# A change to a kernel

A Trainium2 kernel in raw Bass. Each change is traced through the code before it is run; then its result is given, and at the end why.

## The inputs

From the reference program:

~~~python
kernel_name = 'mk_adj_ffn_d4_adj_r2_8b2232'
~~~

The reference program's inputs, by name, type and shape:

~~~text
x: float32 [64, 128, 128]
adj: float32 [64, 128, 128]
L0_gnn_W_rel: float32 [128, 128]
L0_gnn_b_rel: float32 [128]
L0_gnn_W_root: float32 [128, 128]
L0_gnn_ln_gamma: float32 [128]
L0_gnn_ln_beta: float32 [128]
L0_ffn_U_i: float32 [128, 128]
L0_ffn_V_i: float32 [128, 128]
L0_ffn_b_i: float32 [128]
L0_ffn_U_f: float32 [128, 128]
L0_ffn_V_f: float32 [128, 128]
L0_ffn_b_f: float32 [128]
L0_ffn_U_c: float32 [128, 128]
L0_ffn_V_c: float32 [128, 128]
L0_ffn_b_c: float32 [128]
L0_ffn_U_o: float32 [128, 128]
L0_ffn_V_o: float32 [128, 128]
L0_ffn_b_o: float32 [128]
L1_gnn_weight: float32 [256, 128]
L1_gnn_bias: float32 [128]
L1_ffn_Wr: float32 [128, 8]
L1_ffn_br: float32 [8]
L1_ffn_W1: float32 [8, 128, 256]
L1_ffn_b1: float32 [8, 256]
L1_ffn_W2: float32 [8, 256, 128]
L1_ffn_b2: float32 [8, 128]
L1_ffn_gamma: float32 [128]
L1_ffn_beta: float32 [128]
L2_gnn_Wq: float32 [128, 128]
L2_gnn_Wk: float32 [128, 128]
L2_gnn_Wv: float32 [128, 128]
L2_gnn_Wo: float32 [128, 128]
L2_gnn_bo: float32 [128]
L2_ffn_Wr: float32 [128, 8]
L2_ffn_W1s: float32 [128, 512]
L2_ffn_b1s: float32 [512]
L2_ffn_W2s: float32 [512, 128]
L2_ffn_b2s: float32 [128]
L2_ffn_W1p: float32 [8, 128, 512]
L2_ffn_b1p: float32 [8, 512]
L2_ffn_W2p: float32 [8, 512, 128]
L2_ffn_b2p: float32 [8, 128]
L3_gnn_weight: float32 [128, 128]
L3_gnn_bias: float32 [128]
L3_ffn_router_w: float32 [32, 128]
L3_ffn_router_b: float32 [32]
L3_ffn_W1: float32 [32, 128, 32]
L3_ffn_b1: float32 [32, 32]
L3_ffn_W2: float32 [32, 32, 128]
L3_ffn_b2: float32 [32, 128]
~~~

## The kernel

This version passes the check below. Parts that the changes do not touch are left out, as marked.

~~~python
import concourse.bass as bass
from concourse import mybir
from contextlib import ExitStack
FP32 = mybir.dt.float32
INT32 = mybir.dt.int32
UINT32 = mybir.dt.uint32
ALU = mybir.AluOpType
ACT = mybir.ActivationFunctionType
AX = mybir.AxisListType
P = 128
B, T, H = 64, 128, 128
G = 4
NG = B // G
GW = G * T
# ... lines 15 to 19 left out
HEADS = 8
HD = H // HEADS
HP = 32
HC = P // HP
NC = HEADS // HC
# ... lines 25 to 32 left out
def pipelined(eng, n, parts):
    depth = max(lag for lag, _ in parts)
    first = depth + 2 + depth % 2
    def one(j):
        for lag, emit in parts:
            if 0 <= j - lag < n:
                emit(j - lag, (j - lag) % 2, (j - lag) // 2)
    for j in range(first):
        one(j)
    with eng.Fori(first // 2, n // 2) as half:
        for u in range(2):
            for lag, emit in parts:
                emit(2 * half + (u - lag), (u - lag) % 2, half + (u - lag) // 2)
    for j in range(n, n + depth):
        one(j)
# ... lines 48 to 53 left out
def unrolled(n, parts):
    in_turn(n, [(lag, lambda i, emit=emit: emit(i, i % 2, i // 2)) for lag, emit in parts])
def reused(eng, sem, i, lag, per=1):
    if isinstance(i, int) and i < lag:
        return
    eng.wait_ge(sem, (i - (lag - 1)) * per)
def program(nc, a, out):
    ctx = ExitStack()
    with ctx:
        def sb(name, shape, dt=FP32):
            return ctx.enter_context(nc.sbuf_tensor(name, shape, dt))
# ... lines 65 to 68 left out
        def lb(name, shape, dt=FP32):
            return layers[0].enter_context(nc.sbuf_tensor(name, shape, dt))
# ... lines 71 to 76 left out
        def sems(phase, names):
            release()
            held.extend(nc.alloc_semaphore(name=f"{phase}_{n}") for n in names.split())
            return type("Signals", (), dict(zip(names.split(), held)))
        X = sb("X", [P, B * H])
# ... lines 82 to 84 left out
        EXP = sb("EXP", [P, 6144])
        BANKS = ctx.enter_context(nc.psum_tensor("BANKS", [P, 8, 512], FP32))
        PS = [BANKS[:, k, :] for k in range(8)]
        ident = sb("ident", [P, P])
        ones = sb("ones", [P, P])
# ... lines 90 to 101 left out
        WC = sb("WC", [P, 2, GW])
        WD = sb("WD", [P, 2, GW])
# ... lines 104 to 108 left out
        def cols(t, i, w=GW, at=0, n=None):
            n = w if n is None else n
            return t[:, i * w + at:i * w + at + n] if isinstance(i, int) else t[:, bass.ds(i * w + at, n)]
        def tile(t, k):
            return t[:, k * T:(k + 1) * T]
# ... lines 114 to 120 left out
        setup = type("Signals", (), {n: ctx.enter_context(nc.semaphore("setup_" + n)) for n in ("zero", "const", "load")})
# ... lines 122 to 149 left out
        with nc.Block() as block:
            @block.gpsimd
            def _(pool):
                pool.memset(ident[:], 0.0).then_inc(s.zero, 1)
# ... lines 154 to 157 left out
                pool.wait_ge(s.zero, 1)
# ... lines 159 to 169 left out
        s = sems("l0", "in0 in1 adjT_ps adjT raw mv var rstd t1 t2 t3 t3b t4 r2 xn x1 h_ps hT hw_ps hw conv relu back x2 "
# ... lines 171 to 175 left out
        with nc.Block() as block:
            @block.sync
            def _(sp):
                def load(i, par, half):
# ... lines 180 to 182 left out
                    sp.dma_start(cols(X, i).rearrange("p (b j) -> p b j", b=G), dgroup(x_v, i)).then_inc(sin, 16)
                pipelined(sp, NG, [(0, load)])
            @block.vector
            def _(v):
# ... lines 187 to 189 left out
                def norm(i, par, half):
# ... lines 191 to 195 left out
                    v.tensor_tensor(cols(X, i), cols(X, i), WC[:, par], ALU.add).then_inc(s.x1, 1)
                def add(i, par, half):
                    v.wait_ge(s.back, i + 1)
                    v.wait_ge(s.x1, i + 1)
                    v.tensor_tensor(cols(X, i), cols(X, i), PS[4], ALU.add).then_inc(s.x2, 1)
# ... lines 201 to 261 left out
            def _(act):
                def adjT(i, par, half):
                    act.wait_ge(s.adjT_ps, i + 1)
                    act.copy(cols(AT, i), PS[0]).then_inc(s.adjT, 1)
# ... lines 266 to 269 left out
                def hw(i, par, half):
                    act.wait_ge(s.hw_ps, i + 1)
                    act.copy(WC2[:, par], PS[2]).then_inc(s.hw, 1)
                def relu(i, par, half):
                    act.wait_ge(s.conv, i + 1)
                    reused(act, s.back, i, 2)
                    act.activation(WD[:, par], PS[3], ACT.Relu, bias=W["b0"][:]).then_inc(s.relu, 1)
                def xT(i, par, half):
                    act.wait_ge(s.x_ps, i + 1)
                    dst = FEAT_v[:, G * i:G * i + G, :] if isinstance(i, int) else FEAT_v[:, bass.ds(i * G, G), :]
                    act.copy(dst, PS[5].rearrange("p (b t) -> p b t", b=G)).then_inc(s.xT, 1)
# ... lines 281 to 283 left out
        s = sems("rnn", "zero x_even x_odd g i o gt it ot hc ig c ct h w")
# ... lines 285 to 296 left out
        with nc.Block() as block:
# ... lines 298 to 304 left out
            def _(pool):
                pool.memset(HS[:, 0:B], 0.0).then_inc(s.zero, 1)
                pool.memset(cell[:, 1, :], 0.0).then_inc(s.zero, 1)
            @block.tensor
            def _(pe):
# ... lines 310 to 315 left out
                def turn(j, par, prefetch):
                    for u in range(STEPS):
                        step = j * STEPS + u
                        pe.wait_ge(s.h if step else s.zero, step if step else 2)
                        for gate_at, (gate, sem) in enumerate(zip("ico", (s.i, s.g, s.o))):
                            pe.matmul(PS[2 * gate_at + par][:, u * B:(u + 1) * B], wr["V" + gate][:],
                                      cols(HS, j, STEPS * B, u * B, B), start=False, stop=True,
# ... lines 323 to 325 left out
                        for _ in range(2 if prefetch and u < 6 else 3):
                            pe.matmul(PS[7][:, 0:half], ident[:], cols(FEAT, j, STEPS * B, 0, half), start=True, stop=True)
# ... lines 328 to 334 left out
            def _(act):
                def turn(j, par):
                    for u in range(STEPS):
                        step, sp_ = j * STEPS + u, u % 2
                        for at, (gate, made, done, f) in enumerate((("i", s.i, s.it, ACT.Sigmoid), ("c", s.g, s.gt, ACT.Tanh),
                                                                    ("o", s.o, s.ot, ACT.Sigmoid))):
                            act.wait_ge(made, step + 1)
                            act.activation(gates[:, at, sp_, :], PS[2 * at + par][:, u * B:(u + 1) * B], f,
# ... lines 343 to 349 left out
            def _(v):
                def turn(j, par):
                    for u in range(STEPS):
# ... lines 353 to 355 left out
                        v.tensor_tensor(hc[:, q, :], cols(HS, j, STEPS * B, u * B, B), cell[:, 1 - q, :],
# ... lines 357 to 363 left out
                        v.wait_ge(s.ot, step + 1)
                        v.wait_ge(s.ct, step + 1)
                        v.tensor_tensor(cols(HS, j, STEPS * B, (u + 1) * B, B), gates[:, 2, q, :], tanhc[:, q, :],
                                        ALU.mult).then_inc(s.h, 1)
                v.wait_ge(s.zero, 2)
# ... lines 369 to 371 left out
        s = sems("l1", "w in0 in1 sum inv inv2 adjn adjT_ps adjT h h_ps x1 raw mv var rstd xn x_ps xT xw_ps xw conv relu back x2 "
# ... lines 373 to 379 left out
        with nc.Block() as block:
            @block.sync
            def _(sp):
# ... lines 383 to 389 left out
                pipelined(sp, NG, [(0, load)])
            @block.gpsimd
            def _(pool):
                def hidden(i, par, half):
                    reused(pool, s.h_ps, i, 2)
                    src = HS_v[:, G * i:G * i + G, :] if isinstance(i, int) else HS_v[:, bass.ds(i * G, G), :]
# ... lines 396 to 400 left out
                pipelined(pool, NG, [(0, hidden), (1, dev), (3, dev2)])
            @block.vector
            def _(v):
                def rows(i, par, half):
                    v.wait_ge((s.in0, s.in1)[par], 16 * half + 16)
                    v.reduce_sum(ROWS[:, par, 0, :], STAGE[:, par].rearrange("p (b j) -> p b j", b=G), AX.X).then_inc(s.sum, 1)
                    v.wait_ge(s.sum, i + 1)
                    v.tensor_scalar(ROWS[:, par, 1, :], ROWS[:, par, 0, :], DENOM_EPS, None, ALU.add).then_inc(s.inv, 1)
                    v.wait_ge(s.inv, i + 1)
                    v.reciprocal(ROWS[:, par, 0, :], ROWS[:, par, 1, :]).then_inc(s.inv2, 1)
# ... lines 411 to 415 left out
                def add(i, par, half):
                    v.wait_ge(s.h_ps, i + 1)
                    v.tensor_tensor(cols(X, i), cols(X, i), PS[0], ALU.add).then_inc(s.x1, 1)
                    wait_apart(v, s.x1, i + 1)
# ... lines 420 to 424 left out
                def add2(i, par, half):
                    v.wait_ge(s.back, i + 1)
                    v.tensor_tensor(cols(X, i), cols(X, i), PS[5], ALU.add).then_inc(s.x2, 1)
# ... lines 428 to 433 left out
                pipelined(v, NG, [(4, norm2), (2, norm), (1, add), (3, add2), (1, rows)])
            @block.tensor
            def _(pe):
                def hidden(i, par, half):
                    pe.wait_ge(s.h, i + 1)
                    reused(pe, s.x1, i, 1)
# ... lines 440 to 454 left out
                def conv(i, par, half):
# ... lines 456 to 459 left out
                    for k in range(G):
                        last = pe.matmul(tile(PS[4], k), tile(WC[:, par], k), tile(WC2[:, par], k),
                                         start=False, stop=True, skip_group_check=True)
                    last.then_inc(s.conv, 1)
                def back(i, par, half):
                    pe.wait_ge(s.relu, i + 1)
                    reused(pe, s.x2, i, 1)
                    transpose4(pe, PS[5], WD[:, par], s.back)
# ... lines 468 to 472 left out
                pipelined(pe, NG, [(3, conv), (2, xT), (0, hidden), (3, back), (2, adjT), (2, project), (4, feat)])
            @block.scalar
            def _(act):
                def adjT(i, par, half):
                    act.wait_ge(s.adjT_ps, i + 1)
                    reused(act, s.conv, i, 2)
                    act.copy(WC2[:, par], PS[1]).then_inc(s.adjT, 1)
                def xT(i, par, half):
                    act.wait_ge(s.x_ps, i + 1)
                    reused(act, s.conv, i, 2)
                    act.copy(WB[:, par], PS[2]).then_inc(s.xT, 1)
                def xw(i, par, half):
                    act.wait_ge(s.xw_ps, i + 1)
                    reused(act, s.conv, i, 2)
                    act.copy(WC[:, par], PS[3]).then_inc(s.xw, 1)
                def relu(i, par, half):
                    act.wait_ge(s.conv, i + 1)
                    reused(act, s.back, i, 2)
                    act.activation(WD[:, par], PS[4], ACT.Relu, bias=b1g[:]).then_inc(s.relu, 1)
                def feat(i, par, half):
                    act.wait_ge(s.y_ps, i + 1)
                    for k in range(G):
                        last = act.activation(cols(FEAT, i, GW, k * T, T), tile(PS[6], k), ACT.Copy,
                                              accum_out=cols(XM, i, G, k, 1))
                    last.then_inc(s.feat, 1)
                act.wait_ge(s.w, 3 * 16)
                pipelined(act, NG, [(3, relu), (2, xT), (2, adjT), (2, xw), (4, feat)])
        s = sems("route", "w br lg m nm e sm rs rw ld l1 l2 scl sc m2 nm2 e2 sm2 rs2 rw2 top idx d ed den w1 w2 idf "
# ... lines 501 to 517 left out
        W2_1 = EXP[:, 0:E1 * F1].rearrange("p (c d) -> p c d", d=H)
# ... lines 519 to 522 left out
        with nc.Block() as block:
# ... lines 524 to 537 left out
            def _(pe):
# ... lines 539 to 541 left out
                pe.matmul(PS[1][0:B, 0:E1], ones[0:B, 0:B], R[:, 4, :], start=True, stop=True).then_inc(s.ld, 1)
                pe.wait_ge(s.wd, 1)
                pe.transpose(PS[2][0:E1, 0:B], R[:, 14, :], ident[0:B, 0:B]).then_inc(s.wdT, 1)
                pe.wait_ge(s.diag2, 1)
                pe.matmul(PS[3][:, 0:4 * B], ones[0:B, :], DIAG[:].rearrange("p a b k -> p (a b k)"),
# ... lines 547 to 554 left out
            def _(act):
                act.wait_ge(s.nm, 1)
                act.activation(R[:, 2, :], R[:, 0, :], ACT.Exp, bias=c1[:, 0:1], accum_out=c1[:, 1:2]).then_inc(s.e, 1)
                act.wait_ge(s.nm2, 1)
                act.activation(R[:, 8, :], R[:, 6, :], ACT.Exp, bias=c1[:, 2:3], accum_out=c1[:, 3:4]).then_inc(s.e2, 1)
                act.wait_ge(s.d, 1)
                act.activation(R[:, 11, 1:2], R[:, 11, 0:1], ACT.Exp).then_inc(s.ed, 1)
            @block.vector
            def _(v):
# ... lines 564 to 567 left out
                v.tensor_reduce(c1[:, 0:1], R[:, 0, :], AX.X, ALU.max, negate=True).then_inc(s.nm, 1)
                v.wait_ge(s.e, 1)
                v.reciprocal(R[:, 3, 0:1], c1[:, 1:2]).then_inc(s.rs, 1)
# ... lines 571 to 575 left out
                v.reciprocal(R[:, 7, :], R[:, 5, :]).then_inc(s.l2, 1)
# ... lines 577 to 581 left out
                v.tensor_reduce(c1[:, 2:3], R[:, 6, :], AX.X, ALU.max, negate=True).then_inc(s.nm2, 1)
                v.wait_ge(s.e2, 1)
                v.reciprocal(R[:, 3, 1:2], c1[:, 3:4]).then_inc(s.rs2, 1)
# ... lines 585 to 587 left out
                v.max(R[:, 12, :], R[:, 10, :]).then_inc(s.top, 1)
                v.wait_ge(s.top, 1)
# ... lines 590 to 596 left out
                v.reciprocal(R[:, 13, 0:1], R[:, 11, 2:3]).then_inc(s.w1, 1)
# ... lines 598 to 606 left out
                for k in range(2):
                    v.tensor_scalar(DIAG[:, 0, :, k], ident[0:B, 0:B], R[:, 13, k:k + 1], None, ALU.mult).then_inc(s.diag, 1)
                    last = v.tensor_scalar(DIAG[:, 1, :, k], ident[0:B, 0:B], IDXF[:, k:k + 1], None, ALU.mult)
# ... lines 610 to 618 left out
                v.reciprocal(RW0[:], WBC[:].rearrange("p (b k) -> p b k", k=2)[:, :, 0])
# ... lines 620 to 623 left out
        s = sems("ex1", "w0 w1 w2 w3 h_ps gelu y_ps fb bet m1 z raw mv var rstd n x1")
        R_W1 = 4
        s_w = (s.w0, s.w1, s.w2, s.w3)
        W1S = EXP[:, E1 * F1:E1 * F1 + R_W1 * 2 * F1].rearrange("p (a k f) -> p a k f", a=R_W1, k=2)
        HB, FB, M1, D1 = WF, WA, WB, WD
        Z1 = WC[:].rearrange("p a n -> p (a n)")[:, 0:4 * H].rearrange("p (a n) -> p a n", a=4)
        W2f = W2_1.rearrange("p c d -> p (c d)")
        with nc.Block() as block:
# ... lines 632 to 641 left out
            def _(pool):
                def biased(i):
                    reused(pool, s.y_ps, i, 2)
                    pool.tensor_scalar(FB[:, i % 2, 0:T], cols(FEAT, i, T), BM[:, i:i + 1], RW0[:, i:i + 1], ALU.add, ALU.mult
                                       ).then_inc(s.fb, 1)
                def beta(i):
                    if i % G == 0:
                        x = cols(X, i // G).rearrange("p (b h) -> p b h", b=G)
                        pool.tensor_tensor(x, x, bet[:].unsqueeze(1).to_broadcast([P, G, H]), ALU.add).then_inc(s.bet, 1)
# ... lines 651 to 659 left out
            def _(pe):
                def up(i):
                    pe.wait_ge(s_w[i % R_W1], 32 * (i // R_W1 + 1))
                    reused(pe, s.gelu, i, 2)
                    for k in range(2):
                        for c in range(C1):
                            last = pe.matmul(tile(PS[i % 2], k * C1 + c), W1S[:, i % R_W1, k, c * P:(c + 1) * P], cols(FEAT, i, T),
                                             start=True, stop=True)
                    last.then_inc(s.h_ps, 1)
                def down(i):
# ... lines 670 to 672 left out
                    pe.matmul(tile(bank, 0), FB[:, i % 2, 0:T], ident[:], start=True, stop=False)
# ... lines 674 to 698 left out
            def _(v):
                def mix(i):
                    par, bank = i % 2, PS[2 + i % 2]
                    v.wait_ge(s.m1, i + 1)
                    v.scalar_tensor_tensor(Z1[:, i % 4, :], tile(bank, 1), WBC[:, 2 * i + 1:2 * i + 2], M1[:, par, 0:H], ALU.mult, ALU.add
                                           ).then_inc(s.z, 1)
                def stats(i):
                    v.wait_ge(s.z, i + 1)
                    v.bn_stats(STATSB[:, i % 2, 0, :], Z1[:, i % 4, :]).then_inc(s.raw, 1)
                def aggr(i):
                    wait_apart(v, s.raw, i + 1)
                    v.bn_aggr(MVB[:, i % 2, 0, :], STATSB[:, i % 2, 0, :]).then_inc(s.mv, 1)
                def norm(i):
                    v.scalar_tensor_tensor(D1[:, i % 2, 0:H], Z1[:, i % 4, :], MVB[:, i % 2, 0, 0:1], gam[:], ALU.subtract, ALU.mult
                                           ).then_inc(s.n, 1)
                def residual(i):
                    v.wait_ge(s.rstd, i + 1)
                    v.wait_ge(s.n, i + 1)
                    v.wait_ge(s.bet, i // G + 1)
                    v.scalar_tensor_tensor(cols(X, i, H), D1[:, i % 2, 0:H], RSB[:, i % 2, 1, 0:1], cols(X, i, H), ALU.mult, ALU.add
                                           ).then_inc(s.x1, 1)
                v.wait_ge(load_e1, 3 * 16)
                in_turn(B, [(2, aggr), (1, mix), (3, norm), (3, residual), (1, stats)])
        layer()
        s = sems("l2a", "w zero raw mv var rstd xn x_ps xT keep v_ps v x1 scaled")
# ... lines 724 to 751 stand in the diff
                    pool.wait_ge(s.xT, i + 1)
                    pool.tensor_copy(cols(FEAT, i), WB[:, par]).then_inc(s.keep, 1)
# ... lines 754 to 760 stand in the diff
                def stats(i, par, half):
                    statistics(v, i, par, STATS, MV, s.raw, s.mv)
                def norm(i, par, half):
# ... lines 764 to 770 stand in the diff
            def _(pe):
                def xT(i, par, half):
                    pe.wait_ge(s.xn, i + 1)
                    reused(pe, s.xT, i, 1)
                    transpose4(pe, PS[0], WA[:, par], s.x_ps)
                def values(i, par, half):
                    pe.wait_ge(s.xT, i + 1)
                    reused(pe, s.v, i, 1)
# ... lines 779 to 785 stand in the diff
                def xT(i, par, half):
                    act.wait_ge(s.x_ps, i + 1)
                    reused(act, s.keep, i, 2)
                    reused(act, s.v_ps, i, 2)
                    act.copy(WB[:, par], PS[0]).then_inc(s.xT, 1)
                def values(i, par, half):
# ... lines 792 to 815 stand in the diff
                    reused(pe, s.qk, i, 1)
                    for at, wt in enumerate((WqP, WkP)):
                        for c in range(NC):
                            last = pe.matmul(tile(PS[6], at * NC + c), wt[:, c * HC:(c + 1) * HC, :].rearrange("p h d -> p (h d)"),
                                             cols(FEAT, i, T), start=True, stop=True)
# ... lines 821 to 867 stand in the diff
                    act.wait_ge(s.qk_ps, i + 1)
                    reused(act, s.score, i, 2, 2)
                    act.copy(QKS[:, par], PS[6]).then_inc(s.qk, 1)
                def exps(i, par, half):
                    reused(act, s.pT, i, 2, 2)
                    for k in range(2):
# ... lines 874 to 883 stand in the diff
                    reused(v, s.ex, i, 2, 2)
# ... lines 885 to 891 stand in the diff
                    for k in range(2):
                        v.wait_ge(s.pT, 2 * i + k + 1)
                        adj = cols(AT, i, T).unsqueeze(1).to_broadcast([P, 4, T])
                        v.scalar_tensor_tensor(PTA[:, par, 4 * k * T:4 * (k + 1) * T].rearrange("p (n t) -> p n t", n=4),
                                               adj, ADJ_EPS, PS[4 + k].rearrange("p (n t) -> p n t", n=4),
# ... lines 897 to 910 stand in the diff
        wr2 = lb("wr2", [H, E2])
        LG = lb("LG", [P, 2, G, E2])
        TOP = lb("TOP", [P, 2, G, 8])
        IDX = lb("IDX", [P, 2, G, 8], UINT32)
        IDXG = lb("IDXG", [P, 2, G, 2])
        TH = lb("TH", [P, 2, 2, G])
        OH = lb("OH", [P, NG, G, 2, E2])
        PFA = lb("PFA", [P, NG, G, 2])
        MR = lb("MR", [P, 4, G, E2])
        MS = lb("MS", [P, E2])
        CAR = lb("CAR", [P, 4, E2])
        RB = lb("RB", [P, G, E2])
        PP = lb("PP", [P, G, 2, E2])
        EBASE = lb("EBASE", [P, G, E2])
        UPPER = lb("UPPER", [P, P])
        b1_2 = lb("b1_2", [P, C2])
        B1P = lb("B1P", [E2, F2])
        B2BC = lb("B2BC", [P, E2, H])
        B2SH = lb("B2SH", [P, H])
        ROW2 = H + 1
        R_SEND = 7
        s_sent = (s.sent0, s.sent1, s.sent2, s.sent3, s.sent4, s.sent5, s.sent6)
        OUTBOX = FEAT[:, 0:R_SEND * 2 * G * ROW2].rearrange("p (a n k w) -> p a n k w", a=R_SEND, n=2, k=G)
# ... lines 934 to 936 left out
        W1_sh, W2_sh = WC[:, 0], WC[:, 1].rearrange("p (c d) -> p c d", d=H)
        HSH = EXP[:, 0:2 * C2 * GW].rearrange("p (a n) -> p a n", a=2)
# ... lines 939 to 943 left out
        made2 = nc.dram_tensor("scratch_made2", (2 * B * T + 2 * E2 * P, H), FP32, kind="Internal").ap()
        load_sh = ctx.enter_context(nc.semaphore("load_sh"))
        load_e2 = ctx.enter_context(nc.semaphore("load_e2"))
        with nc.Block() as block:
# ... lines 948 to 963 left out
            def _(pool):
# ... lines 965 to 970 left out
                pool.affine_select(out=UPPER[:], in_=ones[:], compare_op=ALU.is_gt, fill=0.0, base=0,
# ... lines 972 to 986 left out
            def _(pe):
                def xT(i):
                    pe.wait_ge(s.xn, i + 1)
                    reused(pe, s.xT, i, 1)
                    for k in range(G):
                        last = pe.transpose(tile(PS[0], k), OUTBOX[:, i % R_SEND, 0, k, 0:H], ident[:])
# ... lines 993 to 1015 left out
                def rank(i):
# ... lines 1017 to 1022 left out
                    for k in range(G - 1):
                        rest = MR[:, i % 4, k, :].unsqueeze(1).to_broadcast([P, G - 1 - k, E2])
                        pe.matmul(PS[6][:, (k + 1) * E2:G * E2].rearrange("p (g e) -> p g e", e=E2), ones[:], rest,
                                  start=False, stop=False, skip_group_check=True)
                    before = CAR[:, i % 4, :].unsqueeze(1).to_broadcast([P, G, E2])
                    pe.matmul(dst.rearrange("p (g e) -> p g e", e=E2), ones[:], before,
# ... lines 1029 to 1033 left out
            def _(act):
                def xT(i):
# ... lines 1036 to 1038 left out
                    act.copy(WB[:, i % 2], PS[0]).then_inc(s.xT, 1)
                def twin(i):
                    act.wait_ge(s.xn, i + 1)
                    act.copy(OUTBOX[:, i % R_SEND, 1, :, 0:H], OUTBOX[:, i % R_SEND, 0, :, 0:H]).then_inc(s.twin, 1)
# ... lines 1043 to 1055 left out
            def _(v):
                def stats(i):
                    statistics(v, i, i % 2, STATS, MV, s.raw, s.mv)
                def norm(i):
                    slot, par = i % R_SEND, i % 2
                    v.wait_ge(s.rstd, i + 1)
                    if i >= R_SEND:
                        v.wait_ge(s_sent[slot], 2 * G * 16 * (i // R_SEND))
                    v.tensor_copy(OUTBOX_I[:, slot, :, :, H], IDS[:, :, G * i:G * i + G]).then_inc(s.ids, 1)
                    for k in range(G):
                        last = v.tensor_scalar(OUTBOX[:, slot, 0, k, 0:H], cols(X, G * i + k, H), MV[:, par, k, 0:1],
                                               RS[:, par, 1, k:k + 1], ALU.subtract, ALU.mult)
                    last.then_inc(s.xn, 1)
                def top(i):
# ... lines 1070 to 1075 left out
                    last.then_inc(s.top, 1)
                    wait_apart(v, s.top, i + 1)
# ... lines 1078 to 1082 left out
                def choice(i):
# ... lines 1084 to 1090 left out
                    v.tensor_tensor(OH[:, i], iota8[:].unsqueeze(1).unsqueeze(1).to_broadcast([P, G, 2, E2]),
                                    IDXG[:, par].unsqueeze(3).to_broadcast([P, G, 2, E2]), ALU.is_equal).then_inc(s.oh, 1)
# ... lines 1093 to 1096 left out
                    v.reduce_sum(MS[:], MR[:, ring].rearrange("p g e -> p e g"), AX.X).then_inc(s.ms, 1)
                    v.wait_ge(s.ms, i + 1)
                    v.tensor_tensor(CAR[:, (i + 1) % 4, :], CAR[:, ring, :], MS[:], ALU.add).then_inc(s.car, 1)
                def place(i):
# ... lines 1101 to 1104 left out
                    v.tensor_tensor(PP[:], OH[:, i], RB[:].unsqueeze(2).to_broadcast([P, G, 2, E2]), ALU.mult).then_inc(s.pp, 1)
                    v.wait_ge(s.pp, i + 1)
                    v.reduce_sum(PFA[:, i], PP[:], AX.X).then_inc(s.pf, 1)
                    v.wait_ge(s.pf, i + 1)
                    v.tensor_copy(POS[:, :, G * i:G * i + G].rearrange("p n g -> p g n"), PFA[:, i]).then_inc(s.pos, 1)
                def add(i):
                    v.wait_ge(s.y, i + 1)
                    v.tensor_tensor(cols(X, i), cols(X, i), PS[4 + i % 2], ALU.add).then_inc(s.add, 1)
                v.wait_ge(s.ctab, 4)
                in_turn(NG, [(1, norm), (0, stats), (3, top), (6, place), (4, choice), (4, add)])
        s = sems("ex2", "tot sh zr blank b0 ai bi nt tri cu ge sel prp prv dd row ex oneh bb bt b2 tab in0 in1 in2 in3 in4 in5 t_ps xT h_ps "
# ... lines 1116 to 1120 left out
        room = lambda at, n: EXP[:, at:at + n]
# ... lines 1122 to 1143 left out
        with nc.Block() as block:
# ... lines 1145 to 1179 left out
            def _(pe):
                pe.matmul(PS[7][:, 0:E2], ones[:], CAR[:, NG % 4, :], start=True, stop=True).then_inc(s.tot, 1)
# ... lines 1182 to 1186 left out
                def turn(t):
                    pe.wait_ge(s_in[t % R_IN], 16 * (t // R_IN + 1))
                    reused(pe, s.xT, t, 2)
                    pe.transpose(PS[t % 2][:, 0:P], XI[:, t % R_IN, 0:H], ident[:]).then_inc(s.t_ps, 1)
# ... lines 1191 to 1222 left out
            def _(v):
# ... lines 1224 to 1232 left out
                v.tensor_tensor(CUP[:], TRI[:], NTF[:].unsqueeze(1).to_broadcast([P, E2, E2]), ALU.mult).then_inc(s.cu, 1)
                v.wait_ge(s.cu, 1)
                v.reduce_sum(CUM[:], CUP[:], AX.X).then_inc(s.cu, 1)
                v.wait_ge(s.cu, 2)
                v.tensor_tensor(GE, TT.unsqueeze(2).to_broadcast([P, NT2, E2]), CUM[:].unsqueeze(1).to_broadcast([P, NT2, E2]),
                                ALU.is_ge).then_inc(s.ge, 1)
                v.wait_ge(s.ge, 1)
                v.reduce_sum(TOE, GE, AX.X).then_inc(s.sel, 1)
                v.tensor_tensor(PRP, GE, NTF[:].unsqueeze(1).to_broadcast([P, NT2, E2]), ALU.mult).then_inc(s.prp, 1)
                v.wait_ge(s.prp, 1)
                v.reduce_sum(PREV, PRP, AX.X).then_inc(s.prv, 1)
                v.wait_ge(s.sel, 1)
                v.tensor_scalar(EOF[:], TOE, float(E2 - 1), None, ALU.min).then_inc(s.ex, 1)
                v.wait_ge(s.prv, 1)
                v.tensor_tensor(DD, TT, PREV, ALU.subtract).then_inc(s.dd, 1)
                v.wait_ge(s.ex, 1)
                v.tensor_scalar(ONEH, EOF[:], PIDX[:, 0:1], None, ALU.is_equal).then_inc(s.oneh, 1)
                v.tensor_copy(EOFI[:], EOF[:]).then_inc(s.ex, 1)
# ... lines 1251 to 1254 left out
                v.wait_ge(s.ex, 2)
# ... lines 1256 to 1258 left out
                v.tensor_tensor(B2BC[:], B2BC[:], B2SH[:].unsqueeze(1).to_broadcast([P, E2, H]), ALU.add).then_inc(s.b2, 1)
# ... lines 1260 to 1276 left out
        s = sems("l3", "w raw mv var rstd xn x_ps xT sw_ps sw conv x1 raw2 mv2 var2 rstd2 nb xn2 ids twin f_ps f "
                       "lg_ps lg top idx idf hot ms car rk rb pp pf pos neg posw dw dws g1 ctab got0 got1 got2 half used blank "
                       "sent0 sent1 sent2 sent3 sent4 sent5 sent6")
        s_got = (s.got0, s.got1, s.got2)
        GOT = EXP[:, 0:3 * 2 * GW].rearrange("p (a n k) -> p a n k", a=3, n=2)
# ... lines 1282 to 1313 left out
        W1_3 = EXP[:, 3072:3072 + E3 * F3]
        load_e3 = ctx.enter_context(nc.semaphore("load_e3"))
        with nc.Block() as block:
            @block.sync
            def _(sp):
# ... lines 1319 to 1322 left out
                def fetch(i):
                    reused(sp, s.used, i, 3)
                    for n in range(2):
                        rows = made2[n * B * T + i * GW:n * B * T + (i + 1) * GW, :].rearrange("(k p) h -> p k h", k=G)
                        sp.dma_start(GOT[:, i % 3, n, :].rearrange("p (k h) -> p k h", k=G), rows).then_inc(s_got[i % 3], 16)
# ... lines 1328 to 1420 left out
            def _(act):
                def xT(i):
                    act.wait_ge(s.x_ps, i + 1)
                    reused(act, s.sw_ps, i, 2)
                    act.copy(WB[:, i % 2], PS[0]).then_inc(s.xT, 1)
                def support(i):
                    act.wait_ge(s.sw_ps, i + 1)
                    reused(act, s.conv, i, 2)
                    act.copy(WC2[:, i % 2], PS[1]).then_inc(s.sw, 1)
                def norm2(i):
                    slot, par = i % R_SEND3, i % 2
# ... lines 1432 to 1437 left out
                    act.copy(OUTBOX3[:, slot, :, 0:H], cols(X, i).rearrange("p (k h) -> p k h", k=G)).then_inc(s.twin, 1)
                def feat(i):
                    act.wait_ge(s.f_ps, i + 1)
                    reused(act, s.lg_ps, i, 2)
                    act.copy(WF[:, i % 2], PS[4]).then_inc(s.f, 1)
                in_turn(NG, [(1, xT), (1, support), (3, norm2), (3, feat)])
            @block.vector
            def _(v):
# ... lines 1446 to 1461 left out
                def add(i):
                    v.wait_ge(s.conv, i + 1)
                    v.scalar_tensor_tensor(cols(X, i), PS[2 + i % 2], 0.0, cols(X, i), ALU.max, ALU.add).then_inc(s.x1, 1)
                    wait_apart(v, s.x1, i + 1)
                    statistics(v, i, i % 2, STATSB, MVB, s.raw2, s.mv2)
                def shift(i):
                    slot, par = i % R_SEND3, i % 2
                    v.wait_ge(s.rstd2, i + 1)
                    if i >= R_SEND3:
                        v.wait_ge(s_sent3[slot], G * 16 * (i // R_SEND3))
                    v.tensor_copy(OUTBOX3_I[:, slot, :, H + 2], IDS3[:, G * i:G * i + G]).then_inc(s.ids, 1)
# ... lines 1473 to 1475 left out
                def top(i):
                    par = i % 2
                    v.wait_ge(s.lg_ps, i + 1)
                    v.tensor_tensor(LG3[:, par], PS[5][:, 0:G * E3].rearrange("p (g e) -> p g e", g=G),
                                    rb3[:].unsqueeze(1).to_broadcast([P, G, E3]), ALU.add).then_inc(s.lg, 1)
# ... lines 1481 to 1483 left out
                    last.then_inc(s.top, 1)
                    wait_apart(v, s.top, i + 1)
# ... lines 1486 to 1488 left out
                def choice(i):
# ... lines 1490 to 1494 left out
                    v.tensor_tensor(HOT[:, ring], iota32[:].unsqueeze(1).to_broadcast([P, G, E3]),
                                    IDXG3[:, par, :, 0].unsqueeze(2).to_broadcast([P, G, E3]), ALU.is_equal).then_inc(s.hot, 1)
                    v.wait_ge(s.hot, i + 1)
                    v.reduce_sum(MS3[:], HOT[:, ring].rearrange("p g e -> p e g"), AX.X).then_inc(s.ms, 1)
                    v.wait_ge(s.ms, i + 1)
                    v.tensor_tensor(CAR3[:, (i + 1) % 4, :], CAR3[:, ring, :], MS3[:], ALU.add).then_inc(s.car, 1)
                def place(i):
# ... lines 1502 to 1507 left out
                    v.reduce_sum(PF3[:, i % 2, :], PP3[:], AX.X).then_inc(s.pf, 1)
# ... lines 1509 to 1521 left out
        s = sems("ex3", "tot ai bi nt b0 tri cu zr blank ge sel prp prv ex dd row oh flip oneh tab bb bt xn t_ps xT h_ps h hT_ps hT y_ps y "
# ... lines 1523 to 1557 left out
        with nc.Block() as block:
# ... lines 1559 to 1597 left out
            def _(pe):
                pe.matmul(PS[7][:, 0:E3], ones[:], CAR3[:, NG % 4, :], start=True, stop=True).then_inc(s.tot, 1)
# ... lines 1600 to 1604 left out
                pe.transpose(PS[5][0:1, 256:256 + NT3], ROWF3[0:NT3, :], ident[0:NT3, 0:NT3]).then_inc(s.flip, 1)
# ... lines 1606 to 1610 left out
                def turn(t):
                    pe.wait_ge(s.xn, t + 1)
                    reused(pe, s.xT, t, 2)
                    pe.transpose(PS[t % 2][:, 0:P], XN3[:, t % 4, :], ident[:]).then_inc(s.t_ps, 1)
# ... lines 1615 to 1624 left out
                def flip(t):
                    q = t // 4
                    if t % 4 == 3:
                        pe.wait_ge(s.h, q + 1)
                        reused(pe, s.hT, q, 2)
                        pe.transpose(tile(PS[4], q % 2), HRAW[:, q % 2, :], ident[:]).then_inc(s.hT_ps, 1)
# ... lines 1631 to 1666 left out
            def _(v):
# ... lines 1668 to 1676 left out
                v.tensor_tensor(CUP3, TRI3, NTF3[:].unsqueeze(1).to_broadcast([P, E3, E3]), ALU.mult).then_inc(s.cu, 1)
                v.wait_ge(s.cu, 1)
                v.reduce_sum(CUM3[:], CUP3, AX.X).then_inc(s.cu, 1)
# ... lines 1680 to 1683 left out
                v.reduce_sum(TOE3, LE3, AX.X).then_inc(s.sel, 1)
                v.wait_ge(s.prp, 1)
                v.reduce_sum(PREV3, PRP3, AX.X).then_inc(s.prv, 1)
                v.wait_ge(s.sel, 1)
                v.tensor_scalar(EOF3, TOE3, float(E3 - 1), None, ALU.min).then_inc(s.ex, 1)
                v.wait_ge(s.prv, 1)
                v.tensor_tensor(DD3, PIDX3[:], PREV3, ALU.subtract).then_inc(s.dd, 1)
                v.wait_ge(s.ex, 1)
# ... lines 1692 to 1696 left out
                v.wait_ge(s.flip, 1)
# ... lines 1698 to 1718 left out
                def result(t):
                    q = t // 4
                    if t % 4 == 3:
# ... lines 1722 to 1724 left out
                        at = (4 * q) % R3
                        v.scalar_tensor_tensor(YO3[:, at:at + 4, :], PS[6 + q % 2].rearrange("p (k h) -> p k h", k=4), 0.0,
                                               XI3[:, at:at + 4, 0:H], ALU.max, ALU.add).then_inc(s.y, 1)
# ... lines 1728 to 1752 left out
~~~

## The check

Each version is built for the chip and then run in the instruction-level simulator with its race detector on. The run must end, and the outputs must be finite and agree with the reference within bounds. A version can fail by a data race, a semaphore race, a deadlock, NaN or inf, wrong values, a read of memory that it has not written, or a refusal by the build. The simulator fills memory that was never written with NaN and refuses most reads of bytes that still belong to an earlier tile.

## Change 1, to the kernel above

~~~diff
--- before.py
+++ after.py
@@ -724,28 +724,23 @@
         WqP = lb("WqP", [P, HEADS, HP])
         WkP = lb("WkP", [P, HEADS, HP])
         WvT = lb("WvT", [P, H])
-        WoP = lb("WoP", [P, NC, H])
+        WoT = lb("WoT", [P, H])
         bo_b = lb("bo_b", [P, H])
         VAL = AUX
         with nc.Block() as block:
             @block.sync
             def _(sp):
-                sp.wait_ge(s.zero, 3)
+                sp.wait_ge(s.zero, 2)
                 heads = lambda v: v.rearrange("i (h d) -> i h d", h=HEADS)
                 sp.dma_start(WqP[:, :, 0:HD], heads(a["L2_gnn_Wq_T"])).then_inc(s.w, 16)
                 sp.dma_start(WkP[:, :, 0:HD], heads(a["L2_gnn_Wk_T"])).then_inc(s.w, 16)
                 sp.dma_start(WvT[:], a["L2_gnn_Wv_T"]).then_inc(s.w, 16)
                 sp.dma_start(bo_b[:], a["L2_gnn_bo"].partition_broadcast(P)).then_inc(s.w, 16)
-                for chunk in range(NC):
-                    for tile_at in range(HC):
-                        h = HC * (tile_at % 2) + 2 * chunk + tile_at // 2
-                        sp.dma_start(WoP[HP * tile_at:HP * tile_at + HD, chunk, :],
-                                     a["L2_gnn_Wo_T"][h * HD:(h + 1) * HD, :]).then_inc(s.w, 16)
+                sp.dma_start(WoT[:], a["L2_gnn_Wo_T"]).then_inc(s.w, 16)
             @block.gpsimd
             def _(pool):
                 pool.memset(WqP[:], 0.0).then_inc(s.zero, 1)
                 pool.memset(WkP[:], 0.0).then_inc(s.zero, 1)
-                pool.memset(WoP[:], 0.0).then_inc(s.zero, 1)
                 def dev(i, par, half):
                     inverse_deviation(pool, i, par, MV, RS, s.mv, s.var, s.rstd)
                 def keep(i, par, half):
@@ -754,7 +749,7 @@
                     pool.wait_ge(s.xn, i + 1)
                     x = cols(X, i).rearrange("p (b h) -> p b h", b=G)
                     pool.tensor_tensor(x, x, bo_b[:].unsqueeze(1).to_broadcast([P, G, H]), ALU.add).then_inc(s.x1, 1)
-                pool.wait_ge(s.w, 12 * 16)
+                pool.wait_ge(s.w, 5 * 16)
                 pipelined(pool, NG, [(0, dev), (2, keep)])
             @block.vector
             def _(v):
@@ -764,7 +759,7 @@
                     v.wait_ge(s.rstd, i + 1)
                     reused(v, s.x_ps, i, 2)
                     normalise(v, i, par, WA, MV, RS, 1, s.xn)
-                v.wait_ge(s.w, 12 * 16)
+                v.wait_ge(s.w, 5 * 16)
                 v.tensor_scalar(WqP[:], WqP[:], float(HD) ** -0.5, None, ALU.mult).then_inc(s.scaled, 1)
                 pipelined(v, NG, [(1, norm), (0, stats)])
             @block.tensor
@@ -779,7 +774,7 @@
                     for k in range(G):
                         last = pe.matmul(tile(PS[1], k), tile(WB[:, par], k), WvT[:], start=True, stop=True)
                     last.then_inc(s.v_ps, 1)
-                pe.wait_ge(s.w, 12 * 16)
+                pe.wait_ge(s.w, 5 * 16)
                 pipelined(pe, NG, [(2, values), (1, xT)])
             @block.scalar
             def _(act):
@@ -792,24 +787,31 @@
                     act.wait_ge(s.v_ps, i + 1)
                     act.copy(cols(VAL, i), PS[1]).then_inc(s.v, 1)
                 pipelined(act, NG, [(2, values), (1, xT)])
-        s = sems("att", "zero qk_ps qk score top ex pT pTa vp pv inv ot y x1")
+        s = sems("att", "zero qk_ps qk score top ex pT pTa vp pv inv ot oT oc y x1")
         SW = HEADS * T
+        HD1 = HD + 1
         EXS = EXP[:, 0:2 * SW].rearrange("p (a n) -> p a n", a=2)
         PTA = EXP[:, 2 * SW:4 * SW].rearrange("p (a n) -> p a n", a=2)
+        VP = EXP[:, 4 * SW:4 * SW + 2 * HEADS * HD1].rearrange("p (a h d) -> p a h d", a=2, h=HEADS)
         QKS = WA
-        OT, INV = WC, WD
-        VP = EXP[:, 4 * SW:4 * SW + 2 * HEADS * HP].rearrange("p (a h d) -> p a h d", a=2, h=HEADS)
+        OT = WC[:, :, 0:H]
+        OTT = WC[:, :, H:2 * H]
+        INV = WD[:, :, 0:HEADS]
+        ACC = PS[7][:, 0:HEADS * HD1].rearrange("p (h d) -> p h d", h=HEADS)
+        FLIP = PS[7][:, 136:136 + T]
+        OUT = PS[7][:, 264:264 + H]
         NEGMAX = lb("NEGMAX", [P, 2, HEADS])
+        head_of = lambda slot: HC * (slot % 2) + slot // 2
         with nc.Block() as block:
             @block.gpsimd
             def _(pool):
-                pool.memset(VP, 0.0).then_inc(s.zero, 1)
+                pool.memset(VP, 1.0).then_inc(s.zero, 1)
                 pool.wait_ge(s.zero, 1)
                 def vp(i, par, half):
                     reused(pool, s.pv, i, 2)
                     pool.tensor_copy(VP[:, par, :, 0:HD], cols(VAL, i, H).rearrange("p (h d) -> p h d", h=HEADS)
                                      ).then_inc(s.vp, 1)
-                pipelined(pool, B, [(1, vp)])
+                unrolled(B, [(1, vp)])
             @block.tensor
             def _(pe):
                 def qk(i, par, half):
@@ -821,47 +823,39 @@
                     last.then_inc(s.qk_ps, 1)
                 def scores(i, par, half):
                     pe.wait_ge(s.qk, i + 1)
-                    reused(pe, s.ex, i, 1, 2)
+                    reused(pe, s.ex, i, 2, 2)
                     for j in range(HC):
                         rows = slice(HP * j, HP * (j + 1))
                         for c in range(NC):
-                            last = pe.matmul(tile(PS[j], c), QKS[rows, par, c * T:(c + 1) * T],
+                            last = pe.matmul(tile(PS[j], NC * par + c), QKS[rows, par, c * T:(c + 1) * T],
                                              QKS[rows, par, (NC + c) * T:(NC + c + 1) * T], start=True, stop=True)
                         if j % 2:
                             last.then_inc(s.score, 1)
                 def transpose(i, par, half):
                     for k in range(2):
-                        if not isinstance(i, int) or i >= 1:
-                            pe.wait_ge(s.pTa, 2 * i)
-                            if not isinstance(i, int) or i >= 2:
-                                pe.wait_ge(s.x1, i - 1)
+                        if i >= 1:
+                            pe.wait_ge(s.pTa, 2 * (i - 1) + k + 1)
                         pe.wait_ge(s.ex, 2 * i + k + 1)
                         for n in range(4):
                             last = pe.transpose(tile(PS[4 + k], n), tile(EXS[:, par], 4 * k + n), ident[:])
                         last.then_inc(s.pT, 1)
                 def product(i, par, half):
                     pe.wait_ge(s.vp, i + 1)
+                    pe.wait_ge(s.pTa, 2 * i + 2)
                     reused(pe, s.ot, i, 1)
-                    for k in range(NC):
-                        pe.wait_ge(s.pTa, 2 * i + k + 1)
-                        for what in range(2):
-                            for n in range(HC):
-                                h = HC * (n % 2) + 2 * k + n // 2
-                                lhsT = ones[:, 0:HP] if what else VP[:, par, h, :]
-                                at = (2 * what + k) * T
-                                last = pe.matmul(PS[7][HP * n:HP * (n + 1), at:at + T], lhsT,
-                                                 tile(PTA[:, par], 4 * k + n), start=True, stop=True)
+                    for slot in range(HEADS):
+                        h = head_of(slot)
+                        last = pe.matmul(ACC[:, h, :], tile(PTA[:, par], slot), VP[:, par, h, :], start=True, stop=True)
                     last.then_inc(s.pv, 1)
+                def flip(i, par, half):
+                    pe.wait_ge(s.ot, i + 1)
+                    reused(pe, s.oc, i, 1)
+                    pe.transpose(FLIP, OT[:, par], ident[:]).then_inc(s.oT, 1)
                 def output(i, par, half):
-                    pe.wait_ge(s.ot, i + 1)
-                    pe.wait_ge(s.pTa, min(2 * i + 3, 2 * B) if isinstance(i, int) else 2 * i + 3)
-                    if isinstance(i, int) and i == B - 1:
-                        pe.wait_ge(s.x1, i)
-                    for k in range(NC):
-                        last = pe.matmul(PS[4][:, 0:H], OT[:, par, k * T:(k + 1) * T], WoP[:, k, :],
-                                         start=(k == 0), stop=(k == NC - 1))
-                    last.then_inc(s.y, 1)
-                pipelined(pe, B, [(1, scores), (2, transpose), (0, qk), (2, product), (3, output)])
+                    pe.wait_ge(s.oc, i + 1)
+                    reused(pe, s.x1, i, 1)
+                    pe.matmul(OUT, OTT[:, par], WoT[:], start=True, stop=True).then_inc(s.y, 1)
+                unrolled(B, [(3, product), (5, output), (1, scores), (2, transpose), (4, flip), (0, qk)])
             @block.scalar
             def _(act):
                 def qk(i, par, half):
@@ -874,10 +868,14 @@
                         act.wait_ge(s.top, 2 * i + k + 1)
                         for n in range(4):
                             j, c = 2 * k + n // 2, n % 2
-                            last = act.activation(tile(EXS[:, par], 4 * k + n), tile(PS[j], c), ACT.Exp,
+                            last = act.activation(tile(EXS[:, par], 4 * k + n), tile(PS[j], NC * par + c), ACT.Exp,
                                                   bias=NEGMAX[:, par, 4 * k + n:4 * k + n + 1])
                         last.then_inc(s.ex, 1)
-                pipelined(act, B, [(1, exps), (0, qk)])
+                def turned(i, par, half):
+                    act.wait_ge(s.oT, i + 1)
+                    reused(act, s.y, i, 2)
+                    act.copy(OTT[:, par], FLIP).then_inc(s.oc, 1)
+                unrolled(B, [(1, exps), (4, turned), (0, qk)])
             @block.vector
             def _(v):
                 def tops(i, par, half):
@@ -885,7 +883,7 @@
                     for k in range(2):
                         v.wait_ge(s.score, 2 * i + k + 1)
                         v.tensor_reduce(NEGMAX[:, par, 4 * k:4 * k + 4].rearrange("p (j c) -> p j c", j=2),
-                                        BANKS[:, 2 * k:2 * k + 2, 0:NC * T].rearrange("p j (c t) -> p j c t", c=NC),
+                                        BANKS[:, 2 * k:2 * k + 2, par * NC * T:(par + 1) * NC * T].rearrange("p j (c t) -> p j c t", c=NC),
                                         AX.X, ALU.max, negate=True).then_inc(s.top, 1)
                 def weigh(i, par, half):
                     reused(v, s.pv, i, 2)
@@ -897,14 +895,15 @@
                                                ALU.add, ALU.mult).then_inc(s.pTa, 1)
                 def divide(i, par, half):
                     v.wait_ge(s.pv, i + 1)
-                    v.reciprocal(INV[:, par, 0:NC * T], PS[7][:, NC * T:2 * NC * T]).then_inc(s.inv, 1)
+                    v.reciprocal(INV[:, par], ACC[:, :, HD]).then_inc(s.inv, 1)
                     v.wait_ge(s.inv, i + 1)
-                    reused(v, s.y, i, 2)
-                    v.tensor_tensor(OT[:, par, 0:NC * T], PS[7][:, 0:NC * T], INV[:, par, 0:NC * T], ALU.mult).then_inc(s.ot, 1)
+                    reused(v, s.oT, i, 2)
+                    v.tensor_tensor(OT[:, par].rearrange("p (h d) -> p h d", h=HEADS), ACC[:, :, 0:HD],
+                                    INV[:, par].unsqueeze(2).to_broadcast([P, HEADS, HD]), ALU.mult).then_inc(s.ot, 1)
                 def add(i, par, half):
                     v.wait_ge(s.y, i + 1)
-                    v.tensor_tensor(cols(X, i, H), cols(X, i, H), PS[4][:, 0:H], ALU.add).then_inc(s.x1, 1)
-                pipelined(v, B, [(1, tops), (2, weigh), (2, divide), (3, add)])
+                    v.tensor_tensor(cols(X, i, H), cols(X, i, H), OUT, ALU.add).then_inc(s.x1, 1)
+                unrolled(B, [(1, tops), (2, weigh), (3, divide), (5, add)])
         layer()
         s = sems("rt2", "w blank ctab raw mv var rstd xn x_ps xT lg_ps lg top idx idf d th w2 oh m ms car rk rb pp pf pos ids twin sent "
                         "sent0 sent1 sent2 sent3 sent4 sent5 sent6 h_ps gelu y add")
~~~

### Trace

1. The diff, hunk by hunk.
   - `WoP [P,NC,H]` becomes `WoT [P,H]`. Its eight padded DMAs become one, the `WoP` memset goes, and the counts become `s.zero` 2 and `s.w` 5*16.
   - The `att` semaphores gain `oT` and `oc`. `VP` is 17 wide in `EXP`. `OT` and `OTT` share `WC`, and `INV` is in `WD`.
   - `ACC`, `FLIP` and `OUT` are all slices of `PS[7]`.
   - `VP` is memset to 1.0, and the loops become `unrolled`.
   - Scores use half `par` of banks 0-3 with `reused(pe, s.ex, i, 2, 2)`. Exps and tops read that half.
   - Transpose waits lose `x1`. Product writes `ACC`; `flip` (PE) and `turned` (ACT) are new; output reads `OTT` and `WoT`; divide and add read `ACC` and `OUT`.

2. Counts. The DMAs are Wq, Wk, Wv, bo and Wo, so 5*16 = 80, and three engines wait for 80. Two memsets increment `s.zero`, and SP waits for 2. The pads of `WqP` and `WkP` are still zeroed. `WoT` is first read in the next block, after PE has waited for 80. This closes.

3. Space and shapes. `EXP` use is 4*1024 + 2*8*17 = 4368 of 6144 columns. `ACC` is columns 0-135, `FLIP` 136-263 and `OUT` 264-391, all within 512 fp32. `OT` is `WC` columns 0-127 of each half and `OTT` is 128-255. There is no overlap of bytes.

4. Values. Slot 4k+n holds j = 2k+n//2 and c = n%2, so the head is c*HC+j. `head_of` gives HC*(slot%2)+slot//2, the same. `VP[..., HD]` stays 1.0 because `vp` writes only `0:HD`, so `ACC[:, h, HD]` is the row sum. The flip of `OT` puts head*16+d on partitions, which matches the rows of `L2_gnn_Wo_T`. Each product is one matmul with start and stop, so a cleared written-bit in bank 7 harms no open group. The numbers are right.

5. Deadlock? PE at trip j runs product(j-3), output(j-5), scores(j-1), transpose(j-2), flip(j-4), qk(j).
   - At j=10, product(7) needs `pTa` 16 and `ot` 7, both from DVE trip 9. output(5) needs `oc` 6 from ACT trip 9 and `x1` 5 from DVE trip 9.
   - transpose(8) needs `ex` 18 (ACT trip 9) and `pTa` 15 and 16 (DVE trip 9). flip(6) needs `ot` 7 and `oc` 6 from trip 9.
   - ACT turned(6) needs `oT` 7 (PE trip 10) and `y` 5. DVE divide(7) needs `pv` 8 (PE trip 10) and `oT` 6 (trip 9).
   - At the first trips the `reused` guards fall away. At the last, output(63) needs `oc` 64. No cycle appears.

6. Do the relaxed scores collide with exps in one bank? scores(i) needs only `ex` >= 2(i-1), which leaves exps(i-1) open. It also has `pe.wait_ge(s.qk, i + 1)`. ACT issues `(1, exps), (4, turned), (0, qk)`, so exps(i-1) precedes qk(i) in ACT's queue, which the Trainium skill calls strict FIFO. For i=8, `qk` 9 comes after exps(7). tops(8) follows scores(8). Banks 0-3 therefore stay exclusive, closed by the `qk` wait.

7. Byte reuse. `FLIP` is guarded by `reused(pe, s.oc, i, 1)`, `OUT` by `reused(pe, s.x1, i, 1)` and `ACC` by `reused(pe, s.ot, i, 1)`. `OT` has `oT` at lag 2, `OTT` has `y` at lag 2, and `VP` and `PTA` have `pv` at lag 2. PS[4] and PS[5] are guarded per k by `pTa`. Every byte is ordered.

8. Is bank 7 exclusive between engines? The Trainium skill's PSUM page says that two engines on one bank and quadrant at once collide even on disjoint columns, reads against reads included, and asks for guards by bank. Here all three slices span the 128 partitions of one 2 KiB bank.

9. PE against DVE. DVE trip j runs tops(j-1), weigh(j-2), divide(j-3), add(j-5). At trip 10, divide(7) raises `ot` to 8, then add(5) reads `OUT` once `y` >= 6. PE trip 11 opens with product(8), which waits for `vp` 9, `pTa` 18 and `ot` 8. weigh(8), which gives `pTa` 18, comes before divide(7) on DVE. So product(8) is released by the increment that directly precedes add(5). The wait for `x1` 6 stands in output(6), after product(8). Nothing orders product(8), writing columns 0-135 of bank 7, against add(5), reading columns 264-391 of it.

10. PE against ACT. flip(6) is PE trip 10 and turned(6) copies `FLIP` after `oT` 7. On PE next come qk(10) and product(8). The waits of product(8) reach exps(8) on ACT (trip 9) through `pTa` 18, but turned(6) is ACT trip 10. The `oc` 7 waits are in output(6) and flip(7), both later. This pair is unordered too.

11. Another pair. turned(6) and divide(7) read bank 7 from two engines with no link. The former code held PS[7] for one product at a time, with `ot` between PE's writes and DVE's reads.

12. Weighing. Values, counts, space and progress close. The fault found is bank 7 shared by PE, ACT and DVE with guards only per slice. The tightest pair is product(i+3) against add(i), where one `ot` increment releases PE just as DVE turns to add. The bytes themselves never overlap, so the version survives only if bank sharing with disjoint columns goes unflagged. The forecast is a PSUM bank conflict on `PS[7]`, reported as a race in the early trips.

Verdict before the run: it fails with a data race (chance of passing: 39 in 100).

### Result

The version failed with a data race.

~~~text
PsumBankConflict: PSUM bank conflict (core 0): DVE READ(BANKS) and the earlier PE WRITE(BANKS) both use PSUM bank 7, partitions 0-31, and nothing orders them: the earlier instruction is PE instruction #2438 and engine DVE is only synchronized with PE instructions through #2437.
Prior Instruction I-12276 :  PE Matmult wait:S[att_ot]>=1 out=[dt.float32@BANKS_set+3720:[[4096, 128], [1, 128]]] in=[dt.float32@ident_set:[[128, 128], [1, 128]], dt.float32@WC_set:[[1024, 128], [1, 128]]] start_tensor_calc=True stop_tensor_calc=True is_transpose=True tile_size=(128, 128) tile_position=(0, 0)  update:S[att_oT]++1
Current Instruction I-16093 : DVE Reciprocal wait:S[att_pv]>=2 out=[dt.float32@WD_set+512:[[1024, 128], [1, 8]]] in=[dt.float32@BANKS_set+3600:[[4096, 128], [17, 8]]]  update:S[att_inv]++1
~~~

## Trying a fix

Steps 8 to 12 found it: bank 7 is guarded only per slice. `BANKS_set+3720` is `FLIP` written by flip(0), PE #2438; `BANKS_set+3600` is `ACC[:, :, HD]` read by divide(1), whose `att_pv` >= 2 reaches only #2437. The repair tried here chains every bank-7 use.

~~~diff
--- before.py
+++ after.py
@@ -844,4 +844,6 @@
                     pe.wait_ge(s.pTa, 2 * i + 2)
                     reused(pe, s.ot, i, 1)
+                    reused(pe, s.oc, i, 2)
+                    reused(pe, s.x1, i, 3)
                     for slot in range(HEADS):
                         h = head_of(slot)
@@ -849,12 +851,13 @@
                     last.then_inc(s.pv, 1)
                 def flip(i, par, half):
-                    pe.wait_ge(s.ot, i + 1)
+                    pe.wait_ge(s.ot, min(i + 2, B))
                     reused(pe, s.oc, i, 1)
+                    reused(pe, s.x1, i, 2)
                     pe.transpose(FLIP, OT[:, par], ident[:]).then_inc(s.oT, 1)
                 def output(i, par, half):
-                    pe.wait_ge(s.oc, i + 1)
+                    pe.wait_ge(s.oc, min(i + 2, B))
                     reused(pe, s.x1, i, 1)
                     pe.matmul(OUT, OTT[:, par], WoT[:], start=True, stop=True).then_inc(s.y, 1)
-                unrolled(B, [(3, product), (5, output), (1, scores), (2, transpose), (4, flip), (0, qk)])
+                unrolled(B, [(3, product), (1, scores), (2, transpose), (0, qk), (4, flip), (5, output)])
             @block.scalar
             def _(act):
~~~

Bank 7 now runs product(j-3), divide(j-3), flip(j-4), turned(j-4), output(j-5), add(j-5), then the next product. Scores and transpose precede flip, so DVE can reach divide before PE waits for it. The `min` caps and the `x1` wait in flip cover the last trips, which have no product. The risks are a cyclic wait in the changed PE order and a fault in another bank that the first one hid; neither appears in the count. Chance of passing: 87 in 100.

The patched version passed the check.

The run confirms that bank 7 is free of reported conflicts and that the new PE order can be met; the patched version was not run on a chip. The patch cures the fault by one chain of real waits. It gives up the overlap of product, flip and output with the reads by DVE and ACT in bank 7, and keeps the packing. No run tested the new order or any single wait alone. One statement before that run is wrong: `att_pv` >= 2 reaches only the last matmul of product(1), which PE issues before scores(3) and transpose(2). By the listed order, #2437 is the last instruction of transpose(2), directly before flip(0), and DVE reached it through the wait of weigh(2) for `pT` 6. The order given for bank 7 in the patched version also rests on the left-out body of `in_turn`.

## Why change 1 failed

Order is needed per bank and quadrant, whatever the columns: the check's message and the Trainium skill's PSUM page both say so. Formerly `PS[7]` held only product results, handed over by `pv` and `ot`, while output used `PS[4]`. On a chip the failing version is exposed to harm: overlap raises `PSUM_COLLISION` and mostly gives readers wrong data.

The trace in hindsight. The verdict was right. Steps 8 to 11 decided it: one bank for three engines, guarded only by slice. The reported pair, flip(0) with divide(1), is not among the listed pairs; step 12 picked product(i+3) against add(i), which first arises at product(3) in PE's trip 6 and add(0) in DVE's trip 5, both later than trip 4 of the report. Recounted, product(8) and add(5) are indeed unordered, as are turned(6) and divide(7). The patched version orders the former by the `x1` wait in product and the latter by the `ot` wait in flip(6), which now comes after divide(7). Steps 5, 6 and 9 to 11 rested on the left-out body of `in_turn` for issue order; the first run's instruction numbers fit that order. That run settles the doubt in step 12: disjoint columns are flagged.

To carry over. When results read or written by different engines are packed into one PSUM bank, check that every two accesses by different engines to that bank and quadrant are ordered, reads against reads included, across all slices and neighbouring trips, not only each slice's own reuse guard.
